# A change to a kernel

A Trainium2 kernel in Tile for eight cores. Each change is traced through the code before it is run; then its result is given, and at the end why.

## The inputs

From the reference program:

~~~python
kernel_name = 'mk_flamingo_gated_d2_seqx_r4_5016f5'
~~~

The reference program's inputs, by name, type and shape, before any split over the cores:

~~~text
x: bfloat16 [8, 256, 512]
ctx_2048: bfloat16 [8, 256, 512]
g_xattn: bfloat16 [2]
g_ffn: bfloat16 [2]
L0_xattn_Wh: bfloat16 [4, 128, 128]
L0_xattn_wg_w: bfloat16 [512, 512]
L0_xattn_wo_w: bfloat16 [512, 512]
L0_xattn_gn_gamma: bfloat16 [512]
L0_xattn_gn_beta: bfloat16 [512]
L0_ffn_W_up: bfloat16 [512, 512]
L0_ffn_W_down: bfloat16 [512, 512]
L0_ffn_W_gate: bfloat16 [8, 512]
L0_ffn_W_expert: bfloat16 [512, 512]
L1_ffn_w_gate: bfloat16 [512, 64]
L1_ffn_w_shared_up: bfloat16 [512, 256]
L1_ffn_w_shared_down: bfloat16 [128, 512]
L1_ffn_w_up: bfloat16 [64, 512, 128]
L1_ffn_w_down: bfloat16 [64, 64, 512]
~~~

## The kernel

This version passes the check below.

~~~python
from contextlib import ExitStack
import ml_dtypes
import numpy as np
import concourse.bass as bass
from concourse import mybir
BF = mybir.dt.bfloat16
HF = mybir.dt.float16
F32 = mybir.dt.float32
ALU = mybir.AluOpType
ACT = mybir.ActivationFunctionType
AX = mybir.AxisListType
NC8 = [list(range(8))]
D = 512
NE = 64
NPAIR = 33
SC = float(1.0 / np.sqrt(32.0))
def input_shard_spec():
    return {"x": (None, ("core_a", "core_b", "hbm"), None)}
def _tables():
    S, H = 256, 4
    gam = 1.0 - 2.0 ** (-5.0 - np.arange(H, dtype=np.float64))
    idx = np.arange(S, dtype=np.float64)
    expo = idx[None, :] - idx[:, None]
    Dm = np.where(expo[None] <= 0, gam[:, None, None] ** expo[None], 0.0)
    Dn = Dm / np.sqrt(Dm.sum(-1))[:, None, :]
    Dn = Dn / np.sqrt(128.0)
    dn = np.zeros((8, 128, 256), np.float32)
    for c in range(8):
        dn[c] = Dn[:, 32 * c : 32 * c + 32, :].reshape(128, 256)
    pre = np.zeros((8, 4, 2, 8, 256), np.float32)
    b = np.arange(8)
    for c in range(8):
        for half in range(2):
            bp = 4 * half + np.arange(4)
            for R in range(8):
                m = (bp[:, None] < b[None, :]) | ((bp[:, None] == b[None, :]) & (R < c))
                pre[c, :, half, R, :] = np.repeat(m.astype(np.float32), 32, axis=1)
    p = np.arange(128)
    tri = ((p[:, None] < p[None, :]) & (p[:, None] // 32 == p[None, :] // 32)).astype(np.float32)
    bind = (p[:, None] // 32 == np.arange(4)[None, :]).astype(np.float32)
    return dn, pre, tri, bind
def kernel(tc, ins, outs):
    nc = tc.nc
    V, S, G, PE, SY = nc.vector, nc.scalar, nc.gpsimd, nc.tensor, nc.sync
    dn, pre, tri, bind = _tables()
    bf = ml_dtypes.bfloat16
    dn_d = nc.inline_tensor(dn, name="dn_tab")
    pre_d = nc.inline_tensor(pre.astype(bf), name="pre_tab")
    cst_d = nc.inline_tensor(np.concatenate([np.eye(128, dtype=np.float32), tri, bind], axis=1).astype(bf), name="cst_tab")
    idh_d = nc.inline_tensor(np.eye(128, dtype=np.float16), name="idh_tab")
    pid = nc.sync.partition_id()
    S.preload_act_table_set("natural_log_exp_and_others")
    with ExitStack() as st:
        pool = st.enter_context(tc.sbuf_pool(name="sb", bufs=1))
        work = st.enter_context(tc.sbuf_pool(name="wk", bufs=2))
        ps = st.enter_context(tc.psum_pool(name="ps", bufs=4))
        psu = st.enter_context(tc.psum_pool(name="psu", bufs=2))
        acc = st.enter_context(tc.psum_pool(name="acc", bufs=1))
        dram = st.enter_context(tc.tile_pool(name="dr", bufs=1, space=bass.MemoryType.DRAM))
        stA = st.enter_context(ExitStack())
        pa_ = stA.enter_context(tc.sbuf_pool(name="sba", bufs=1))
        def bank(dt=F32, n=512, name="bk"):
            return ps.tile([128, n], dt, name=name, tag="bk")
        def evac2(out, in_, n):
            V.tensor_copy(out[:, 0 : n // 2], in_[:, 0 : n // 2])
            S.copy(out[:, n // 2 : n], in_[:, n // 2 : n])
        cst = pool.tile([128, 260], BF, name="cst")
        idh = pool.tile([128, 128], HF, name="idh")
        xb = pa_.tile([128, 2, D], BF, name="xb")
        ctx = pa_.tile([128, 16, D], BF, name="ctx")
        wh = pa_.tile([128, 4, 128], BF, name="wh")
        wg = pa_.tile([128, 4, D], BF, name="wg")
        wo = pa_.tile([128, 4, D], BF, name="wo")
        wup = pa_.tile([128, 4, D], BF, name="wup")
        wdn = pa_.tile([128, 4, D], BF, name="wdn")
        wex = pa_.tile([128, 4, D], BF, name="wex")
        wgt = pa_.tile([8, D], BF, name="wgt")
        cown = pool.tile([128, 2, D], BF, name="cown")
        dnm = pa_.tile([128, 256], F32, name="dnm")
        prem = pool.tile([4, 2, 8, 256], BF, name="prem")
        gam = pa_.tile([128, D], BF, name="gam")
        bet = pa_.tile([128, D], BF, name="bet")
        gates = pool.tile([128, 4], BF, name="gates")
        wgate1 = pool.tile([128, 4, NE], BF, name="wgate1")
        wsu = pool.tile([128, 4, 256], BF, name="wsu")
        wup1 = pool.tile([128, NE, 4, 128], BF, name="wup1")
        def ktile(w):
            return w[:, :].rearrange("(k p) d -> p k d", p=128)
        def bcast(v, n):
            return v[:].rearrange("(o n) -> o n", o=1).to_broadcast([128, n])
        SY.dma_start(out=xb[:], in_=ins["x"][:, :, :].rearrange("b j d -> (b j) d").rearrange("(t p) d -> p t d", p=128))
        SY.dma_start(out=idh[:], in_=idh_d[:, :])
        SY.dma_start(out=cst[:], in_=cst_d[:, :])
        SY.dma_start(out=wh[:], in_=ins["L0_xattn_Wh"][:, :, :].rearrange("h d e -> d h e"))
        cf = ins["ctx_2048"][:, :, :].rearrange("b s d -> (b s) d").rearrange("(q p) d -> p q d", p=128)
        for i in range(4):
            SY.dma_start(out=ctx[:, 4 * i : 4 * i + 4, :], in_=cf[:, 4 * i : 4 * i + 4, :])
        SY.dma_start(out=dnm[:], in_=dn_d[bass.ds(pid, 1), :, :].rearrange("o p t -> (o p) t"))
        SY.dma_start(out=wg[:], in_=ktile(ins["L0_xattn_wg_w"]))
        SY.dma_start(out=gam[:], in_=bcast(ins["L0_xattn_gn_gamma"], D))
        SY.dma_start(out=bet[:], in_=bcast(ins["L0_xattn_gn_beta"], D))
        SY.dma_start(out=gates[:, 0:2], in_=bcast(ins["g_xattn"], 2))
        SY.dma_start(out=gates[:, 2:4], in_=bcast(ins["g_ffn"], 2))
        SY.dma_start(out=wo[:], in_=ktile(ins["L0_xattn_wo_w"]))
        SY.dma_start(out=wup[:], in_=ktile(ins["L0_ffn_W_up"]))
        SY.dma_start(out=wdn[:], in_=ktile(ins["L0_ffn_W_down"]))
        SY.dma_start(out=wex[:], in_=ktile(ins["L0_ffn_W_expert"]))
        SY.dma_start(out=wgt[:], in_=ins["L0_ffn_W_gate"][:, :])
        for T in range(2):
            SY.dma_start(out=cown[:, T, :], in_=ins["ctx_2048"][4 * T : 4 * T + 4, bass.ds(pid * 32, 32), :])
        SY.dma_start(out=wgate1[:], in_=ins["L1_ffn_w_gate"][:, :].rearrange("(p k) e -> p k e", k=4))
        SY.dma_start(out=prem[:], in_=pre_d[bass.ds(pid, 1), :, :, :, :].rearrange("o b h r t -> (o b) h r t"))
        SY.dma_start(out=wsu[:], in_=ins["L1_ffn_w_shared_up"][:, :].rearrange("(p k) e -> p k e", k=4))
        upv = ins["L1_ffn_w_up"][:, :, :].rearrange("e (p k) h -> p e k h", k=4)
        for i in range(8):
            SY.dma_start(out=wup1[:, 8 * i : 8 * i + 8, :, :], in_=upv[:, 8 * i : 8 * i + 8, :, :])
        ident = cst[:, 0:128]
        trim = cst[:, 128:256]
        bindm = cst[:, 256:260]
        nhalf = pool.tile([128, 2], F32, name="nhalf")
        G.memset(nhalf[:], -0.5)
        ecst = pool.tile([128, NE], F32, name="ecst")
        G.memset(ecst[:], float(np.e))
        epsl = pool.tile([128, 2], F32, name="epsl")
        G.memset(epsl[:, 0:1], 1e-5)
        G.memset(epsl[:, 1:2], 1e-3)
        tg = pool.tile([128, 4], F32, name="tg")
        V.tensor_scalar(out=tg[:], in0=gates[:], scalar1=2.0, scalar2=80.0, op0=ALU.mult, op1=ALU.min)
        S.activation(out=tg[:], in_=tg[:], func=ACT.Exp)
        V.tensor_scalar(out=tg[:], in0=tg[:], scalar1=1.0, scalar2=None, op0=ALU.add)
        V.reciprocal(out=tg[:], in_=tg[:])
        V.tensor_scalar(out=tg[:], in0=tg[:], scalar1=-2.0, scalar2=1.0, op0=ALU.mult, op1=ALU.add)
        def ln_stats(src, eps_col, name, pool_pow=False):
            st6 = work.tile([128, 6], F32, name=name + "s")
            mv = work.tile([128, 2], F32, name=name + "m")
            rs = work.tile([128, 1], F32, name=name + "r")
            V.bn_stats(out=st6[:], in_=src)
            V.bn_aggr(out=mv[:], in_=st6[:])
            if pool_pow:
                V.tensor_scalar(out=rs[:], in0=mv[:, 1:2], scalar1=epsl[:, eps_col : eps_col + 1], scalar2=None, op0=ALU.add)
                G.tensor_tensor(out=rs[:], in0=rs[:], in1=nhalf[:, 0:1], op=ALU.pow)
            else:
                S.activation(out=rs[:], in_=mv[:, 1:2], func=ACT.Ln, bias=epsl[:, eps_col : eps_col + 1])
                S.activation(out=rs[:], in_=rs[:], func=ACT.Exp, scale=-0.5)
            return mv, rs
        def layernorm(src, out, name, pool_pow=False):
            mv, rs = ln_stats(src, 0, name, pool_pow)
            V.tensor_scalar(out=out, in0=src, scalar1=mv[:, 0:1], scalar2=rs[:], op0=ALU.subtract, op1=ALU.mult)
        def transpose_tile(src, dst, strided=False, name="ptt"):
            pt = bank(HF, 1024, name)
            for k in range(4):
                a = src[:, k::4] if strided else src[:, k * 128 : (k + 1) * 128]
                PE.transpose(out=pt[:, k * 128 : k * 128 + 128], in_=a, identity=idh[:])
            evac2(dst.rearrange("p k t -> p (k t)"), pt, 512)
        xf = pa_.tile([128, 2, D], F32, name="xf")
        xT1 = pa_.tile([128, 2, 4, 128], HF, name="xT1")
        for T in range(2):
            xn1 = work.tile([128, D], HF, name="xn")
            layernorm(xb[:, T, :], xn1[:], "l1")
            transpose_tile(xn1, xT1[:, T])
        G.tensor_copy(xf[:], xb[:])
        pw = bank(BF, 1024, "pw")
        whT = pa_.tile([128, 4, 128], BF, name="whT")
        for h in range(4):
            PE.transpose(out=pw[:, h * 128 : h * 128 + 128], in_=wh[:, h, :], identity=ident)
        evac2(whT[:].rearrange("p h e -> p (h e)"), pw, 512)
        pm = bank()
        mh = pa_.tile([128, 4, 128], BF, name="mh")
        for h in range(4):
            PE.matmul(out=pm[:, h * 128 : h * 128 + 128], lhsT=whT[:, h, :], rhs=whT[:, h, :], start=True, stop=True)
        evac2(mh[:].rearrange("p h e -> p (h e)"), pm, 512)
        qT = pa_.tile([128, 4, 256], BF, name="qT")
        for T in range(2):
            pq = bank()
            for h in range(4):
                PE.matmul(out=pq[:, h * 128 : h * 128 + 128], lhsT=mh[:, h, :], rhs=xT1[:, T, h, :], start=True, stop=True)
            V.tensor_copy(qT[:, 0:2, T * 128 : T * 128 + 128], pq[:, 0:256].rearrange("p (h t) -> p h t", h=2))
            S.copy(qT[:, 2:4, T * 128 : T * 128 + 128], pq[:, 256:512].rearrange("p (h t) -> p h t", h=2))
        ctxT = pa_.tile([128, 4, 8, 256], BF, name="ctxT")
        psc = acc.tile([128, 256], F32, name="psc", tag="y0")
        def scores(b):
            for h in range(4):
                PE.matmul(
                    out=psc[32 * h : 32 * h + 32, :], lhsT=qT[:, h, b * 32 : b * 32 + 32], rhs=ctxT[:, h, b, :],
                    start=b == 0, stop=b == 7, tile_position=(0, 32 * h),
                )
        for b in range(8):
            pt = bank(BF, 1024, "ptc")
            for h in range(4):
                for th in range(2):
                    PE.transpose(
                        out=pt[:, h * 256 + th * 128 : h * 256 + th * 128 + 128],
                        in_=ctx[:, 2 * b + th, h * 128 : h * 128 + 128], identity=ident,
                    )
            V.tensor_copy(ctxT[:, 0:2, b, :], pt[:, 0:512].rearrange("p (h t) -> p h t", h=2))
            S.copy(ctxT[:, 2:4, b, :], pt[:, 512:1024].rearrange("p (h t) -> p h t", h=2))
            if b:
                scores(b - 1)
        scores(7)
        am = pa_.tile([128, 256], F32, name="am")
        am1 = pa_.tile([128, 256], F32, name="am1")
        ab = pa_.tile([128, 256], BF, name="ab")
        V.tensor_tensor(out=am[:], in0=psc[:], in1=dnm[:], op=ALU.mult)
        V.tensor_scalar(out=am1[:], in0=am[:], scalar1=1.0, scalar2=None, op0=ALU.max)
        V.scalar_tensor_tensor(out=ab[:], in0=am[:], scalar=-1.0, in1=am1[:], op0=ALU.mult, op1=ALU.max)
        Wg_ = pa_.tile([128, 2, D], HF, name="Wg_")
        Wb_ = pa_.tile([128, 2, D], HF, name="Wb_")
        for T in range(2):
            pg = bank()
            for k in range(4):
                PE.matmul(out=pg[:], lhsT=xT1[:, T, k, :], rhs=wg[:, k, :], start=k == 0, stop=k == 3)
            wr = work.tile([128, D], HF, name="wr")
            S.activation(out=wr[:], in_=pg[:], func=ACT.Relu)
            G.tensor_tensor(out=Wg_[:, T, :], in0=wr[:], in1=gam[:], op=ALU.mult)
            G.tensor_tensor(out=Wb_[:, T, :], in0=wr[:], in1=bet[:], op=ALU.mult)
        pa = bank(BF, 1024, "pa")
        for th in range(2):
            PE.transpose(out=pa[:, th * 128 : th * 128 + 128], in_=ab[:, th * 128 : th * 128 + 128], identity=ident)
        aT = pa_.tile([128, 2, 128], BF, name="aT")
        evac2(aT[:].rearrange("p a b -> p (a b)"), pa, 256)
        oT = pa_.tile([128, 2, 4, 128], BF, name="oT")
        for T in range(2):
            po = bank()
            for h in range(4):
                for b in range(4):
                    for th in range(2):
                        PE.matmul(
                            out=po[:, h * 128 + b * 32 : h * 128 + b * 32 + 32],
                            lhsT=ctx[:, 2 * (4 * T + b) + th, h * 128 : h * 128 + 128], rhs=aT[:, th, h * 32 : h * 32 + 32],
                            start=th == 0, stop=th == 1,
                        )
            evac2(oT[:, T].rearrange("p h t -> p (h t)"), po, 512)
        wyT = pa_.tile([128, 2, 4, 128], HF, name="wyT")
        x1 = pa_.tile([128, 2, D], F32, name="x1")
        for T in range(2):
            pO = bank()
            for h in range(4):
                PE.matmul(out=pO[:, h * 128 : h * 128 + 128], lhsT=oT[:, T, h, :], rhs=wh[:, h, :], start=True, stop=True)
            mvo, rso = ln_stats(pO[:], 1, "lo")
            z = work.tile([128, D], F32, name="z")
            V.scalar_tensor_tensor(out=z[:], in0=pO[:], scalar=mvo[:, 0:1], in1=Wg_[:, T, :], op0=ALU.subtract, op1=ALU.mult)
            wy = work.tile([128, D], HF, name="xn")
            V.scalar_tensor_tensor(out=wy[:], in0=z[:], scalar=rso[:], in1=Wb_[:, T, :], op0=ALU.mult, op1=ALU.add)
            transpose_tile(wy, wyT[:, T])
        for T in range(2):
            p_ = bank()
            for k in range(4):
                PE.matmul(out=p_[:], lhsT=wyT[:, T, k, :], rhs=wo[:, k, :], start=k == 0, stop=k == 3)
            V.scalar_tensor_tensor(out=x1[:, T, :], in0=p_[:], scalar=tg[:, 0:1], in1=xf[:, T, :], op0=ALU.mult, op1=ALU.add)
        wupT = pa_.tile([128, 4, D], BF, name="wupT")
        wdnT = pa_.tile([128, 4, D], BF, name="wdnT")
        for src, dst in ((wup, wupT), (wdn, wdnT)):
            for kk in range(2):
                pt = bank(BF, 1024, "ptw")
                for k2 in range(2):
                    for o in range(4):
                        PE.transpose(
                            out=pt[:, k2 * 512 + o * 128 : k2 * 512 + o * 128 + 128],
                            in_=src[:, o, (2 * kk + k2) * 128 : (2 * kk + k2) * 128 + 128], identity=ident,
                        )
                evac2(dst[:, 2 * kk : 2 * kk + 2, :].rearrange("p k o -> p (k o)"), pt, 1024)
        wgtT = pa_.tile([128, 4, 8], BF, name="wgtT")
        pt = bank(BF, 1024, "ptg")
        for k in range(4):
            PE.transpose(out=pt[:, k * 8 : k * 8 + 8], in_=wgt[:, k * 128 : k * 128 + 128], identity=ident[0:8, 0:8])
        S.copy(wgtT[:].rearrange("p k e -> p (k e)"), pt[:, 0:32])
        v1 = pool.tile([128, 4, 8, 33], BF, name="v1")
        G.memset(v1[:, :, :, 32:33], 1.0)
        pt = bank(BF, 1024, "ptv")
        for k in range(4):
            for T in range(2):
                PE.transpose(out=pt[:, k * 256 + T * 128 : k * 256 + T * 128 + 128], in_=cown[:, T, k * 128 : k * 128 + 128], identity=ident)
        for k in range(4):
            S.copy(v1[:, k, :, 0:32], pt[:, k * 256 : k * 256 + 256].rearrange("p (g c) -> p g c", g=8))
        xT2 = pa_.tile([128, 2, 4, 128], HF, name="xT2")
        uT = pa_.tile([128, 2, 4, 128], HF, name="uT")
        x2 = pool.tile([128, 2, D], F32, name="x2")
        qb = pool.tile([128, 2, D], HF, name="qb")
        for T in range(2):
            xn2 = work.tile([128, D], HF, name="xn")
            layernorm(x1[:, T, :], xn2[:], "l2")
            transpose_tile(xn2, xT2[:, T])
        for T in range(2):
            pl = bank()
            for k in range(4):
                PE.matmul(out=pl[:, 0:8], lhsT=xT2[:, T, k, :], rhs=wgtT[:, k, :], start=k == 0, stop=k == 3)
            t8 = work.tile([128, 8], F32, name="t8")
            V.max(out=t8[:], in_=pl[:, 0:8])
            e2 = work.tile([128, 1], F32, name="e2")
            V.tensor_tensor(out=e2[:], in0=t8[:, 1:2], in1=t8[:, 0:1], op=ALU.subtract)
            S.activation(out=e2[:], in_=e2[:], func=ACT.Exp)
            r1 = work.tile([128, 1], F32, name="r1")
            V.tensor_scalar(out=r1[:], in0=e2[:], scalar1=1.0, scalar2=None, op0=ALU.add)
            V.reciprocal(out=r1[:], in_=r1[:])
            rw = work.tile([128, 1], F32, name="rw")
            V.scalar_tensor_tensor(out=rw[:], in0=e2[:], scalar=r1[:], in1=r1[:], op0=ALU.mult, op1=ALU.add)
            V.tensor_tensor(out=rw[:], in0=rw[:], in1=tg[:, 2:3], op=ALU.mult)
            pu = bank()
            for o in range(4):
                for k in range(4):
                    PE.matmul(out=pu[:, o * 128 : o * 128 + 128], lhsT=wupT[:, k, o * 128 : o * 128 + 128], rhs=xT2[:, T, k, :], start=k == 0, stop=k == 3)
            pe_ = bank()
            for k in range(4):
                PE.matmul(out=pe_[:], lhsT=xT2[:, T, k, :], rhs=wex[:, k, :], start=k == 0, stop=k == 3)
            ud = uT[:, T].rearrange("p k t -> p (k t)")
            V.tensor_scalar(out=ud[:, 0:256], in0=pu[:, 0:256], scalar1=0.0, scalar2=None, op0=ALU.max)
            S.activation(out=ud[:, 256:512], in_=pu[:, 256:512], func=ACT.Relu)
            V.scalar_tensor_tensor(out=x1[:, T, :], in0=pe_[:], scalar=rw[:], in1=x1[:, T, :], op0=ALU.mult, op1=ALU.add)
            pd = bank()
            for k in range(4):
                PE.matmul(out=pd[:], lhsT=uT[:, T, k, :], rhs=wdnT[:, k, :], start=k == 0, stop=k == 3)
            V.scalar_tensor_tensor(out=x2[:, T, :], in0=pd[:], scalar=tg[:, 2:3], in1=x1[:, T, :], op0=ALU.mult, op1=ALU.add)
            layernorm(x2[:, T, :], qb[:, T, :], "l3")
        stA.close()
        pb_ = st.enter_context(tc.sbuf_pool(name="sbb", bufs=1, reuse_waits="tile"))
        wdn1 = pb_.tile([128, NPAIR, D], BF, name="wdn1")
        SY.dma_start(out=wdn1[:, 32, :], in_=ins["L1_ffn_w_shared_down"][:, :])
        dnv = ins["L1_ffn_w_down"][:, :, :].rearrange("(j e2) h d -> (e2 h) j d", e2=2)
        for i in range(4):
            SY.dma_start(out=wdn1[:, 8 * i : 8 * i + 8, :], in_=dnv[:, 8 * i : 8 * i + 8, :])
        rT = pb_.tile([128, 2, 4, 128], HF, name="rT")
        x3 = pb_.tile([128, 2, D], F32, name="x3")
        xT4 = pb_.tile([128, 2, 4, 128], HF, name="xT4")
        every = [pb_.tile([4, 8, NE], BF, name="every%d" % T) for T in range(2)]
        gt = [pb_.tile([128, 32, 128], BF, name="gt%d" % T) for T in range(2)]
        hT = [pb_.tile([128, NPAIR, 128], BF, name="hT%d" % T) for T in range(2)]
        fin = [pb_.tile([128, 8, D], BF, name="fin%d" % T) for T in range(2)]
        def attention(T):
            pr = [bank(name="pr%d" % i) for i in range(2)]
            for g4 in range(4):
                sl = slice(32 * g4, 32 * g4 + 32)
                pT = work.tile([128, 4, D], BF, name="pT")
                for nt in range(4):
                    pk = psu.tile([128, 512], F32, name="pk", tag="up")
                    PE.matmul(out=pk[:], lhsT=cown[sl, T, nt * 128 : nt * 128 + 128], rhs=qb[sl, T, :], start=True, stop=True, tile_position=(32 * g4, 0))
                    S.activation(out=pT[:, nt, :], in_=pk[:], func=ACT.Exp, scale=SC)
                for mt in range(4):
                    o = (mt % 2) * 132 + g4 * 33
                    for nt in range(4):
                        PE.matmul(out=pr[mt // 2][:, o : o + 33], lhsT=pT[:, nt, mt * 128 : mt * 128 + 128], rhs=v1[:, nt, 4 * T + g4, :], start=nt == 0, stop=nt == 3)
            for i in range(2):
                prv = pr[i][:, 0:264].rearrange("p (m c) -> p m c", c=33)
                rc = work.tile([128, 8], F32, name="rc")
                V.reciprocal(out=rc[:], in_=prv[:, :, 32])
                V.tensor_tensor(
                    out=rT[:, T, 2 * i : 2 * i + 2, :].rearrange("p m (g c) -> p (m g) c", c=32), in0=prv[:, :, 0:32],
                    in1=rc[:].rearrange("p (m o) -> p m o", o=1).to_broadcast([128, 8, 32]), op=ALU.mult,
                )
            pt = bank(HF, 1024, "ptr")
            for mt in range(4):
                PE.transpose(out=pt[:, mt * 128 : mt * 128 + 128], in_=rT[:, T, mt, :], identity=idh[:])
            V.scalar_tensor_tensor(out=x3[:, T, :], in0=pt[:, 0:512], scalar=tg[:, 1:2], in1=x2[:, T, :], op0=ALU.mult, op1=ALU.add)
            xn4 = work.tile([128, D], HF, name="xn")
            layernorm(x3[:, T, :], xn4[:], "l4", pool_pow=T == 1)
            transpose_tile(xn4, xT4[:, T], strided=True)
        def routing(T):
            pl = bank()
            for k in range(4):
                PE.matmul(out=pl[:, 0:NE], lhsT=xT4[:, T, k, :], rhs=wgate1[:, k, :], start=k == 0, stop=k == 3)
            lgt = work.tile([128, NE], F32, name="lgt")
            V.tensor_copy(lgt[:], pl[:, 0:NE])
            m8 = work.tile([128, 8], F32, name="m8")
            sel = work.tile([128, NE], BF, name="sel")
            V.max(out=m8[:], in_=lgt[:])
            V.tensor_scalar(out=sel[:], in0=lgt[:], scalar1=m8[:, 5:6], scalar2=None, op0=ALU.is_ge)
            pc = bank()
            PE.matmul(out=pc[0:4, 0:NE], lhsT=bindm, rhs=sel[:], start=True, stop=True)
            cnt = work.tile([4, NE], BF, name="cnt")
            V.tensor_copy(cnt[:], pc[0:4, 0:NE])
            with tc.collective(replica_groups=NC8, shared_outs=[every[T][:]], sems=1) as cc:
                (recv,) = cc.sems
                cc.remote_dma_broadcast_einops(every[T][:], cnt[:], remote_sem=recv, repeat="R p f -> S p R f")
                cc.wait_inc(recv, 16, acquire=[every[T][:]])
            sg = work.tile([128, NE], F32, name="sg")
            if T == 0:
                S.activation(out=sg[:], in_=lgt[:], func=ACT.Exp, scale=-1.0)
            else:
                V.tensor_scalar(out=sg[:], in0=lgt[:], scalar1=-1.0, scalar2=None, op0=ALU.mult)
                G.tensor_tensor(out=sg[:], in0=ecst[:], in1=sg[:], op=ALU.pow)
            V.tensor_scalar(out=sg[:], in0=sg[:], scalar1=1.0, scalar2=None, op0=ALU.add)
            V.reciprocal(out=sg[:], in_=sg[:])
            V.tensor_tensor(out=sg[:], in0=sg[:], in1=sel[:], op=ALU.mult)
            sw = work.tile([128, 1], F32, name="sw")
            V.reduce_sum(out=sw[:], in_=sg[:], axis=AX.X)
            V.reciprocal(out=sw[:], in_=sw[:])
            V.tensor_scalar(out=sg[:], in0=sg[:], scalar1=sw[:], scalar2=None, op0=ALU.mult)
            pp = bank()
            PE.matmul(out=pp[:, 0:NE], lhsT=trim, rhs=sel[:], start=True, stop=False)
            for half in range(T + 1):
                for R in range(8):
                    PE.matmul(
                        out=pp[:, 0:NE], lhsT=prem[:, half, R, T * 128 : T * 128 + 128], rhs=every[half][:, R, :],
                        start=False, stop=half == T and R == 7,
                    )
            wt = work.tile([128, NE], BF, name="wt")
            V.scalar_tensor_tensor(out=wt[:], in0=pp[:, 0:NE], scalar=256.0, in1=sg[:], op0=ALU.is_lt, op1=ALU.mult)
            pt = bank(BF, 1024, "ptw2")
            PE.transpose(out=pt[0:NE, 0:128], in_=wt[:], identity=ident)
            wT = work.tile([NE, 128], BF, name="wT")
            V.tensor_copy(wT[:], pt[0:NE, 0:128])
            wTd = dram.tile([NE, 128], BF, name="wTd%d" % T)
            SY.dma_start(out=wTd[:], in_=wT[:])
            wTv = wTd[:].rearrange("(j e2) t -> e2 j t", e2=2)
            for q in range(2):
                for e2_ in range(2):
                    SY.dma_start(
                        out=gt[T][64 * e2_ : 64 * e2_ + 64, 16 * q : 16 * q + 16, :],
                        in_=wTv[e2_ : e2_ + 1, 16 * q : 16 * q + 16, :].to_broadcast([64, 16, 128]),
                    )
        def moe_up(T):
            pu = psu.tile([128, 512], F32, name="pk", tag="up")
            for half in range(2):
                for k in range(4):
                    PE.matmul(out=pu[:, half * 128 : half * 128 + 128], lhsT=wsu[:, k, 128 * half : 128 * half + 128], rhs=xT4[:, T, k, :], start=k == 0, stop=k == 3)
            sgt = work.tile([128, 512], BF, name="sgt")
            S.activation(out=sgt[:, 0:128], in_=pu[:, 128:256], func=ACT.Silu)
            V.tensor_tensor(out=hT[T][:, 32, :], in0=sgt[:, 0:128], in1=pu[:, 0:128], op=ALU.mult)
            for jj in range(8):
                hs = hT[T][:, 4 * jj : 4 * jj + 4, :].rearrange("p j t -> p (j t)")
                for par in range(2):
                    lo = slice(64 * par, 64 * par + 64)
                    pu = psu.tile([128, 512], F32, name="pk", tag="up")
                    for a in range(4):
                        e = 2 * (4 * jj + a) + par
                        for k in range(4):
                            PE.matmul(out=pu[:, a * 128 : a * 128 + 128], lhsT=wup1[:, e, k, :], rhs=xT4[:, T, k, :], start=k == 0, stop=k == 3)
                    sgt = work.tile([128, 512], BF, name="sgt")
                    S.activation(out=sgt[lo, :], in_=pu[0:64, :], func=ACT.Silu)
                    V.tensor_tensor(out=hs[lo, :], in0=sgt[lo, :], in1=pu[64:128, :], op=ALU.mult)
                gs = gt[T][:, 4 * jj : 4 * jj + 4, :].rearrange("p j t -> p (j t)")
                G.tensor_tensor(out=hs, in0=hs, in1=gs, op=ALU.mult)
        def moe_down(T):
            yo = pb_.tile([128, D], BF, name="yo%d" % T)
            py = acc.tile([128, D], F32, name="py", tag="y%d" % T)
            order = [32] + list(range(32))
            for n_, j in enumerate(order):
                PE.matmul(out=py[:], lhsT=hT[T][:, j, :], rhs=wdn1[:, j, :], start=n_ == 0, stop=n_ == 32)
            V.scalar_tensor_tensor(out=yo[:], in0=py[:], scalar=tg[:, 3:4], in1=x3[:, T, :], op0=ALU.mult, op1=ALU.add)
            with tc.collective(replica_groups=NC8, shared_outs=[fin[T][:]], sems=1) as cc:
                (recv,) = cc.sems
                cc.remote_dma_broadcast_einops(fin[T][:], yo[:], remote_sem=recv, repeat="R p f -> S p R f")
                cc.wait_inc(recv, 16, acquire=[fin[T][:]])
            ov = outs[0][:, :, :].rearrange("(t b) (r j) d -> t b j r d", t=2, r=8)
            for b in range(4):
                SY.dma_start(out=ov[T, b], in_=fin[T][32 * b : 32 * b + 32, :, :])
        attention(0)
        routing(0)
        attention(1)
        routing(1)
        moe_up(0)
        moe_down(0)
        moe_up(1)
        moe_down(1)
~~~

## The check

Each version is built for the chip and then run in the instruction-level simulator with its race detector on. The run must end, and the outputs must be finite and agree with the reference within bounds. A version can fail by a data race, a semaphore race, a deadlock, NaN or inf, wrong values, a read of memory that it has not written, or a refusal by the build. The simulator fills memory that was never written with NaN and refuses most reads of bytes that still belong to an earlier tile. Tile gives a tile its slot at its first write; tiles of one tag take their slots in the order in which the code first writes them, while other ready work may be reordered; a deadlock over slots is found when the kernel is built.

## Change 1, to the kernel above

~~~diff
--- before.py
+++ after.py
@@ -13,6 +13,8 @@
 D = 512
 NE = 64
 NPAIR = 33
+NTANH = 3
+GUARD_ENGINES = (mybir.EngineType.PE, mybir.EngineType.Activation, mybir.EngineType.DVE)
 SC = float(1.0 / np.sqrt(32.0))
 def input_shard_spec():
     return {"x": (None, ("core_a", "core_b", "hbm"), None)}
@@ -64,6 +66,12 @@
         def evac2(out, in_, n):
             V.tensor_copy(out[:, 0 : n // 2], in_[:, 0 : n // 2])
             S.copy(out[:, n // 2 : n], in_[:, n // 2 : n])
+        warm = pool.tile([128, D], BF, name="warm")
+        V.memset(warm[:], 0.0)
+        def warm_up(n):
+            pw_ = bank(name="pwarm")
+            for _ in range(n):
+                PE.matmul(out=pw_[:], lhsT=warm[:, 0:128], rhs=warm[:], start=True, stop=True)
         cst = pool.tile([128, 260], BF, name="cst")
         idh = pool.tile([128, 128], HF, name="idh")
         xb = pa_.tile([128, 2, D], BF, name="xb")
@@ -119,8 +127,9 @@
         bindm = cst[:, 256:260]
         nhalf = pool.tile([128, 2], F32, name="nhalf")
         G.memset(nhalf[:], -0.5)
-        ecst = pool.tile([128, NE], F32, name="ecst")
-        G.memset(ecst[:], float(np.e))
+        one4 = pool.tile([4, 1], BF, name="one4")
+        G.memset(one4[:], 1.0)
+        warm_up(9)
         epsl = pool.tile([128, 2], F32, name="epsl")
         G.memset(epsl[:, 0:1], 1e-5)
         G.memset(epsl[:, 1:2], 1e-3)
@@ -230,23 +239,6 @@
                             start=th == 0, stop=th == 1,
                         )
             evac2(oT[:, T].rearrange("p h t -> p (h t)"), po, 512)
-        wyT = pa_.tile([128, 2, 4, 128], HF, name="wyT")
-        x1 = pa_.tile([128, 2, D], F32, name="x1")
-        for T in range(2):
-            pO = bank()
-            for h in range(4):
-                PE.matmul(out=pO[:, h * 128 : h * 128 + 128], lhsT=oT[:, T, h, :], rhs=wh[:, h, :], start=True, stop=True)
-            mvo, rso = ln_stats(pO[:], 1, "lo")
-            z = work.tile([128, D], F32, name="z")
-            V.scalar_tensor_tensor(out=z[:], in0=pO[:], scalar=mvo[:, 0:1], in1=Wg_[:, T, :], op0=ALU.subtract, op1=ALU.mult)
-            wy = work.tile([128, D], HF, name="xn")
-            V.scalar_tensor_tensor(out=wy[:], in0=z[:], scalar=rso[:], in1=Wb_[:, T, :], op0=ALU.mult, op1=ALU.add)
-            transpose_tile(wy, wyT[:, T])
-        for T in range(2):
-            p_ = bank()
-            for k in range(4):
-                PE.matmul(out=p_[:], lhsT=wyT[:, T, k, :], rhs=wo[:, k, :], start=k == 0, stop=k == 3)
-            V.scalar_tensor_tensor(out=x1[:, T, :], in0=p_[:], scalar=tg[:, 0:1], in1=xf[:, T, :], op0=ALU.mult, op1=ALU.add)
         wupT = pa_.tile([128, 4, D], BF, name="wupT")
         wdnT = pa_.tile([128, 4, D], BF, name="wdnT")
         for src, dst in ((wup, wupT), (wdn, wdnT)):
@@ -272,6 +264,39 @@
                 PE.transpose(out=pt[:, k * 256 + T * 128 : k * 256 + T * 128 + 128], in_=cown[:, T, k * 128 : k * 128 + 128], identity=ident)
         for k in range(4):
             S.copy(v1[:, k, :, 0:32], pt[:, k * 256 : k * 256 + 256].rearrange("p (g c) -> p g c", g=8))
+        kmax = pool.tile([4, 2], F32, name="kmax")
+        for T in range(2):
+            sq = work.tile([128, D], BF, name="sq")
+            G.tensor_tensor(out=sq[:], in0=cown[:, T, :], in1=cown[:, T, :], op=ALU.mult)
+            pn = bank()
+            PE.matmul(out=pn[0:4, :], lhsT=bindm, rhs=sq[:], start=True, stop=True)
+            V.reduce_max(out=kmax[:, T : T + 1], in_=pn[0:4, :], axis=AX.X)
+        wyT = pa_.tile([128, 2, 4, 128], HF, name="wyT")
+        x1 = pa_.tile([128, 2, D], F32, name="x1")
+        pOs = []
+        for T in range(2):
+            pO = bank()
+            pOs.append(pO)
+            for h in range(4):
+                PE.matmul(out=pO[:, h * 128 : h * 128 + 128], lhsT=oT[:, T, h, :], rhs=wh[:, h, :], start=True, stop=True)
+        wys = []
+        for T in range(2):
+            mvo, rso = ln_stats(pOs[T][:], 1, "lo")
+            nmr = work.tile([128, 1], F32, name="nmr")
+            V.scalar_tensor_tensor(out=nmr[:], in0=mvo[:, 0:1], scalar=-1.0, in1=rso[:], op0=ALU.mult, op1=ALU.mult)
+            z = work.tile([128, D], HF, name="z")
+            S.activation(out=z[:], in_=pOs[T][:], func=ACT.Identity, scale=rso[:], bias=nmr[:])
+            wy = work.tile([128, D], HF, name="xn")
+            V.tensor_tensor(out=z[:], in0=z[:], in1=Wg_[:, T, :], op=ALU.mult)
+            V.tensor_tensor(out=wy[:], in0=z[:], in1=Wb_[:, T, :], op=ALU.add)
+            wys.append(wy)
+        for T in range(2):
+            transpose_tile(wys[T], wyT[:, T])
+        for T in range(2):
+            p_ = bank()
+            for k in range(4):
+                PE.matmul(out=p_[:], lhsT=wyT[:, T, k, :], rhs=wo[:, k, :], start=k == 0, stop=k == 3)
+            V.scalar_tensor_tensor(out=x1[:, T, :], in0=p_[:], scalar=tg[:, 0:1], in1=xf[:, T, :], op0=ALU.mult, op1=ALU.add)
         xT2 = pa_.tile([128, 2, 4, 128], HF, name="xT2")
         uT = pa_.tile([128, 2, 4, 128], HF, name="uT")
         x2 = pool.tile([128, 2, D], F32, name="x2")
@@ -310,7 +335,8 @@
             for k in range(4):
                 PE.matmul(out=pd[:], lhsT=uT[:, T, k, :], rhs=wdnT[:, k, :], start=k == 0, stop=k == 3)
             V.scalar_tensor_tensor(out=x2[:, T, :], in0=pd[:], scalar=tg[:, 2:3], in1=x1[:, T, :], op0=ALU.mult, op1=ALU.add)
-            layernorm(x2[:, T, :], qb[:, T, :], "l3")
+            layernorm(x2[:, T, :], qb[:, T, :], "l3", pool_pow=T == 1)
+        S.preload_act_table_set("exp_and_others")
         stA.close()
         pb_ = st.enter_context(tc.sbuf_pool(name="sbb", bufs=1, reuse_waits="tile"))
         wdn1 = pb_.tile([128, NPAIR, D], BF, name="wdn1")
@@ -325,19 +351,20 @@
         gt = [pb_.tile([128, 32, 128], BF, name="gt%d" % T) for T in range(2)]
         hT = [pb_.tile([128, NPAIR, 128], BF, name="hT%d" % T) for T in range(2)]
         fin = [pb_.tile([128, 8, D], BF, name="fin%d" % T) for T in range(2)]
-        def attention(T):
-            pr = [bank(name="pr%d" % i) for i in range(2)]
-            for g4 in range(4):
-                sl = slice(32 * g4, 32 * g4 + 32)
-                pT = work.tile([128, 4, D], BF, name="pT")
-                for nt in range(4):
-                    pk = psu.tile([128, 512], F32, name="pk", tag="up")
-                    PE.matmul(out=pk[:], lhsT=cown[sl, T, nt * 128 : nt * 128 + 128], rhs=qb[sl, T, :], start=True, stop=True, tile_position=(32 * g4, 0))
-                    S.activation(out=pT[:, nt, :], in_=pk[:], func=ACT.Exp, scale=SC)
-                for mt in range(4):
-                    o = (mt % 2) * 132 + g4 * 33
-                    for nt in range(4):
-                        PE.matmul(out=pr[mt // 2][:, o : o + 33], lhsT=pT[:, nt, mt * 128 : mt * 128 + 128], rhs=v1[:, nt, 4 * T + g4, :], start=nt == 0, stop=nt == 3)
+        flags = pool.tile([1, 2], mybir.dt.int32, name="flags")
+        def score_bound(T):
+            sq = work.tile([128, D], BF, name="sq")
+            V.tensor_tensor(out=sq[:], in0=qb[:, T, :], in1=qb[:, T, :], op=ALU.mult)
+            pn = bank()
+            PE.matmul(out=pn[0:4, :], lhsT=bindm, rhs=sq[:], start=True, stop=True)
+            qm = work.tile([4, 2], F32, name="qm")
+            V.reduce_max(out=qm[:, 0:1], in_=pn[0:4, :], axis=AX.X)
+            pr_ = work.tile([4, 1], BF, name="prd")
+            V.tensor_tensor(out=pr_[:], in0=qm[:, 0:1], in1=kmax[:, T : T + 1], op=ALU.mult)
+            pf = bank()
+            PE.matmul(out=pf[0:1, 0:1], lhsT=pr_[:], rhs=one4[:], start=True, stop=True)
+            V.tensor_scalar(out=flags[:, T : T + 1], in0=pf[0:1, 0:1], scalar1=4900.0 * 32.0, scalar2=None, op0=ALU.is_gt)
+        def normalise(T, pr):
             for i in range(2):
                 prv = pr[i][:, 0:264].rearrange("p (m c) -> p m c", c=33)
                 rc = work.tile([128, 8], F32, name="rc")
@@ -346,12 +373,46 @@
                     out=rT[:, T, 2 * i : 2 * i + 2, :].rearrange("p m (g c) -> p (m g) c", c=32), in0=prv[:, :, 0:32],
                     in1=rc[:].rearrange("p (m o) -> p m o", o=1).to_broadcast([128, 8, 32]), op=ALU.mult,
                 )
+        def attend(T, true_max):
+            pr = [acc.tile([128, 512], F32, name="pr%d" % i, tag="y%d" % i) for i in range(2)]
+            for g4 in range(4):
+                sl = slice(32 * g4, 32 * g4 + 32)
+                nmb = None
+                if true_max:
+                    nmb = work.tile([128, 4, 128], BF, name="nmb", bufs=1)
+                    for mt in range(4):
+                        pq = bank()
+                        PE.matmul(out=pq[:], lhsT=qb[sl, T, mt * 128 : mt * 128 + 128], rhs=cown[sl, T, :], start=True, stop=True, tile_position=(32 * g4, 0))
+                        mx = work.tile([128, 1], F32, name="mx")
+                        V.reduce_max(out=mx[:], in_=pq[:], axis=AX.X)
+                        V.tensor_scalar(out=mx[:], in0=mx[:], scalar1=-1.0, scalar2=None, op0=ALU.mult)
+                        V.tensor_copy(nmb[:, mt, :], mx[:].to_broadcast([128, 128]))
+                pT = work.tile([128, 4, D], BF, name="pT")
+                for nt in range(4):
+                    pk = bank(name="pk")
+                    PE.matmul(out=pk[:], lhsT=cown[sl, T, nt * 128 : nt * 128 + 128], rhs=qb[sl, T, :], start=True, stop=not true_max, tile_position=(32 * g4, 0))
+                    if true_max:
+                        for mt in range(4):
+                            PE.matmul(out=pk[:, mt * 128 : mt * 128 + 128], lhsT=nmb[:, mt, :], rhs=ident, start=False, stop=mt == 3)
+                    S.activation(out=pT[:, nt, :], in_=pk[:], func=ACT.Exp, scale=SC)
+                for mt in range(4):
+                    o = (mt % 2) * 132 + g4 * 33
+                    for nt in range(4):
+                        PE.matmul(out=pr[mt // 2][:, o : o + 33], lhsT=pT[:, nt, mt * 128 : mt * 128 + 128], rhs=v1[:, nt, 4 * T + g4, :], start=nt == 0, stop=nt == 3)
+            normalise(T, pr)
+        def guard(T):
+            rv = nc.values_load(flags[0:1, T : T + 1], engines=GUARD_ENGINES, min_val=0, max_val=1)
+            with tc.If(rv > 0):
+                attend(T, True)
+        for T in range(2):
+            score_bound(T)
+        def after_attention(T):
             pt = bank(HF, 1024, "ptr")
             for mt in range(4):
                 PE.transpose(out=pt[:, mt * 128 : mt * 128 + 128], in_=rT[:, T, mt, :], identity=idh[:])
             V.scalar_tensor_tensor(out=x3[:, T, :], in0=pt[:, 0:512], scalar=tg[:, 1:2], in1=x2[:, T, :], op0=ALU.mult, op1=ALU.add)
             xn4 = work.tile([128, D], HF, name="xn")
-            layernorm(x3[:, T, :], xn4[:], "l4", pool_pow=T == 1)
+            layernorm(x3[:, T, :], xn4[:], "l4", pool_pow=True)
             transpose_tile(xn4, xT4[:, T], strided=True)
         def routing(T):
             pl = bank()
@@ -372,18 +433,14 @@
                 cc.remote_dma_broadcast_einops(every[T][:], cnt[:], remote_sem=recv, repeat="R p f -> S p R f")
                 cc.wait_inc(recv, 16, acquire=[every[T][:]])
             sg = work.tile([128, NE], F32, name="sg")
-            if T == 0:
-                S.activation(out=sg[:], in_=lgt[:], func=ACT.Exp, scale=-1.0)
-            else:
-                V.tensor_scalar(out=sg[:], in0=lgt[:], scalar1=-1.0, scalar2=None, op0=ALU.mult)
-                G.tensor_tensor(out=sg[:], in0=ecst[:], in1=sg[:], op=ALU.pow)
-            V.tensor_scalar(out=sg[:], in0=sg[:], scalar1=1.0, scalar2=None, op0=ALU.add)
-            V.reciprocal(out=sg[:], in_=sg[:])
-            V.tensor_tensor(out=sg[:], in0=sg[:], in1=sel[:], op=ALU.mult)
+            S.activation(out=sg[:], in_=lgt[:], func=ACT.Tanh, scale=0.5)
+            V.scalar_tensor_tensor(out=sg[:], in0=sg[:], scalar=1.0, in1=sel[:], op0=ALU.add, op1=ALU.mult)
             sw = work.tile([128, 1], F32, name="sw")
             V.reduce_sum(out=sw[:], in_=sg[:], axis=AX.X)
             V.reciprocal(out=sw[:], in_=sw[:])
             V.tensor_scalar(out=sg[:], in0=sg[:], scalar1=sw[:], scalar2=None, op0=ALU.mult)
+            return sel, sg
+        def routing_b(T, sel, sg):
             pp = bank()
             PE.matmul(out=pp[:, 0:NE], lhsT=trim, rhs=sel[:], start=True, stop=False)
             for half in range(T + 1):
@@ -407,28 +464,39 @@
                         out=gt[T][64 * e2_ : 64 * e2_ + 64, 16 * q : 16 * q + 16, :],
                         in_=wTv[e2_ : e2_ + 1, 16 * q : 16 * q + 16, :].to_broadcast([64, 16, 128]),
                     )
-        def moe_up(T):
-            pu = psu.tile([128, 512], F32, name="pk", tag="up")
+        nup = [0]
+        def up_bank():
+            nup[0] += 1
+            return psu.tile([128, 512], F32, name="pu", tag="up") if nup[0] % 2 else bank(name="pu")
+        def gated(T, hs, g_, v_, lo, n, tanh_):
+            if tanh_:
+                th = work.tile([128, 512], F32, name="th")
+                S.activation(out=th[lo, 0:n], in_=g_, func=ACT.Tanh, scale=0.5)
+                V.scalar_tensor_tensor(out=th[lo, 0:n], in0=th[lo, 0:n], scalar=1.0, in1=g_, op0=ALU.add, op1=ALU.mult)
+                V.scalar_tensor_tensor(out=hs, in0=th[lo, 0:n], scalar=0.5, in1=v_, op0=ALU.mult, op1=ALU.mult)
+            else:
+                sgt = work.tile([128, 512], BF, name="sgt")
+                S.activation(out=sgt[lo, 0:n], in_=g_, func=ACT.Silu)
+                V.tensor_tensor(out=hs, in0=sgt[lo, 0:n], in1=v_, op=ALU.mult)
+        def up_shared(T):
+            pu = up_bank()
             for half in range(2):
                 for k in range(4):
                     PE.matmul(out=pu[:, half * 128 : half * 128 + 128], lhsT=wsu[:, k, 128 * half : 128 * half + 128], rhs=xT4[:, T, k, :], start=k == 0, stop=k == 3)
-            sgt = work.tile([128, 512], BF, name="sgt")
-            S.activation(out=sgt[:, 0:128], in_=pu[:, 128:256], func=ACT.Silu)
-            V.tensor_tensor(out=hT[T][:, 32, :], in0=sgt[:, 0:128], in1=pu[:, 0:128], op=ALU.mult)
-            for jj in range(8):
-                hs = hT[T][:, 4 * jj : 4 * jj + 4, :].rearrange("p j t -> p (j t)")
-                for par in range(2):
-                    lo = slice(64 * par, 64 * par + 64)
-                    pu = psu.tile([128, 512], F32, name="pk", tag="up")
-                    for a in range(4):
-                        e = 2 * (4 * jj + a) + par
-                        for k in range(4):
-                            PE.matmul(out=pu[:, a * 128 : a * 128 + 128], lhsT=wup1[:, e, k, :], rhs=xT4[:, T, k, :], start=k == 0, stop=k == 3)
-                    sgt = work.tile([128, 512], BF, name="sgt")
-                    S.activation(out=sgt[lo, :], in_=pu[0:64, :], func=ACT.Silu)
-                    V.tensor_tensor(out=hs[lo, :], in0=sgt[lo, :], in1=pu[64:128, :], op=ALU.mult)
-                gs = gt[T][:, 4 * jj : 4 * jj + 4, :].rearrange("p j t -> p (j t)")
-                G.tensor_tensor(out=hs, in0=hs, in1=gs, op=ALU.mult)
+            gated(T, hT[T][:, 32, :], pu[:, 128:256], pu[:, 0:128], slice(0, 128), 128, False)
+        def up_block(T, jj, tanh_):
+            hs = hT[T][:, 4 * jj : 4 * jj + 4, :].rearrange("p j t -> p (j t)")
+            for par in range(2):
+                lo = slice(64 * par, 64 * par + 64)
+                pu = up_bank()
+                for a in range(4):
+                    e = 2 * (4 * jj + a) + par
+                    for k in range(4):
+                        PE.matmul(out=pu[:, a * 128 : a * 128 + 128], lhsT=wup1[:, e, k, :], rhs=xT4[:, T, k, :], start=k == 0, stop=k == 3)
+                gated(T, hs[lo, :], pu[0:64, :], pu[64:128, :], lo, 512, tanh_)
+        def gate_block(T, jj):
+            hs = hT[T][:, 4 * jj : 4 * jj + 4, :].rearrange("p j t -> p (j t)")
+            G.tensor_tensor(out=hs, in0=hs, in1=gt[T][:, 4 * jj : 4 * jj + 4, :].rearrange("p j t -> p (j t)"), op=ALU.mult)
         def moe_down(T):
             yo = pb_.tile([128, D], BF, name="yo%d" % T)
             py = acc.tile([128, D], F32, name="py", tag="y%d" % T)
@@ -443,11 +511,26 @@
             ov = outs[0][:, :, :].rearrange("(t b) (r j) d -> t b j r d", t=2, r=8)
             for b in range(4):
                 SY.dma_start(out=ov[T, b], in_=fin[T][32 * b : 32 * b + 32, :, :])
-        attention(0)
-        routing(0)
-        attention(1)
-        routing(1)
-        moe_up(0)
+        attend(0, False)
+        guard(0)
+        after_attention(0)
+        ra = [routing(0)]
+        attend(1, False)
+        for jj in range(NTANH):
+            up_block(0, jj, True)
+        guard(1)
+        after_attention(1)
+        ra.append(routing(1))
+        routing_b(0, *ra[0])
+        up_shared(0)
+        for jj in range(NTANH, 8):
+            up_block(0, jj, False)
+        for jj in range(8):
+            gate_block(0, jj)
+        routing_b(1, *ra[1])
         moe_down(0)
-        moe_up(1)
+        up_shared(1)
+        for jj in range(8):
+            up_block(1, jj, False)
+            gate_block(1, jj)
         moe_down(1)
~~~

### Trace

1. The diff, hunk by hunk.
- Constants `NTANH` and `GUARD_ENGINES` (PE, Activation, DVE).
- `warm` (1024 B, pool `sb`), and `warm_up` using one `bk` bank.
- `ecst` becomes `one4`; `warm_up(9)` is called.
- The `wyT`/`x1` block moves below `v1`. It now holds two `pO` banks, and uses `nmr`, a HF `z` and an Identity activation.
- `kmax` is new, with `sq` and a `pn` bank.
- `l3` uses pow for T=1, and a table preload of `exp_and_others` follows.
- `flags` int32, `score_bound`, `normalise`, `attend` (tags `y0`/`y1` and `bk`), and `guard` with `tc.If`.
- `l4` always uses pow; routing uses Tanh and splits into `routing` and `routing_b`.
- `moe_up` splits into `up_shared`, `up_block`, `gate_block`; `up_bank` alternates `up` and `bk`.
- The top-level order changes.

2. Warm-up. `V.memset(warm[:], 0.0)` writes all 512 columns before any matmul reads them. The output is [128,512] fp32, 2048 bytes, exactly one bank. Nothing reads it, and the nine writes share one engine. Closed.

3. The moved output block. Are both `pO` banks safe while held? `bk` has four slots; the two `pO` tiles take two, and each is freed by its statistics and Identity reads. `wys` holds two `xn` tiles against `bufs=2`, and both exist before the first `transpose_tile`, which allocates no `xn`. Its `ptt` takes a free bank. No cycle forms.

4. Values there. `nmr` is (mean × -1) × rs, and Identity gives x·rs - mean·rs, the normalised value. Times `Wg_` plus `Wb_` equals the old formula. `scale=rso[:]` and `bias=nmr[:]` are [128,1] operands, which the Trainium skill's ScalarE page allows. The HF `z` holds normalised numbers of order one.

5. Score bound. `sq` [128,512] against `bindm` [128,4] gives `pn[0:4,:]`, squared column norms per 32-row group. `reduce_max` fills `kmax` columns 0 and 1 before `score_bound` reads them. `pr_` [4,1] with `one4` [4,1] gives a [1,1] sum on partition 0. The sum exceeds each group's product, so by Cauchy–Schwarz an unset flag bounds scaled scores at about 70, and exp(70) is finite in fp32 and bf16. The compare writes 0 or 1 as int32, within `min_val=0, max_val=1`.

6. The guard. Does the body use an engine absent from `GUARD_ENGINES`? `attend(T, True)` issues PE matmuls, Activation Exp, and DVE reductions, copies and `normalise`; no GpSimd or DMA appears. `rT` was already written by `attend(T, False)`, so a skipped branch leaves valid data. If taken, `nmb` with `ident` subtracts the row maximum at the right column, and the ratio is unchanged.

7. Accumulators `y0`/`y1`. The sequence on `y0` is `psc`, `pr0` of T=0, guarded `pr0`, `pr0` of T=1, its guarded one, then `py` of T=0. Each earlier tile's last reader (`am` or `normalise`) precedes the next first write and needs nothing from the later tile. `y1` is alike and ends with `py` of T=1. PSUM count: 4 + 2 + 2 = 8 banks. Within `pr`, groups run one after another on disjoint columns, so a later `start` clears no open group.

8. `up_bank`: odd calls take `up`, even calls `bk`. For T=0 the tanh blocks use calls 1 to 6, `up_shared` call 7, then ten more. Readers are ACT and DVE, which depend on no later bank. `routing(1)` takes `pl` and `pc`, `routing_b(0)` takes `pp` and `pt`; each is drained by DVE. No cycle.

9. `gated` legality. For par=1, `th[64:128]` is written from `pu[0:64]`, as the old Silu path crossed partitions. Each `scalar_tensor_tensor` has one SBUF and one PSUM tensor, satisfying the skill's one-PSUM-input rule. Values: (tanh(g/2)+1)·g·0.5·v is silu(g)·v.

10. Routing. (1 + tanh(x/2))·sel is twice sigmoid times sel, and normalisation cancels the two. `sel` and `sg` of T=0 live until `routing_b(0)`; `routing(1)` takes the second of two slots and no third write comes. `every[0]` is read after its `wait_inc` with acquire. `hT[0]` blocks 0 to 7 are all written before `gate_block`, and `gt[0]` by `routing_b(0)`; `moe_down(0)` follows.

11. Tables. After the preload, Exp, Tanh and Identity remain, and Ln does not return because `l4` uses pow. Silu lies outside the named anchor, but the skill states that a load is put before each activation that needs one.

12. Space, padded to 32 bytes. `sb`: 88640 (including 65536 for `wup1`, 1024 for `warm`). `wk`: 13248 × 2 + 1024 for `nmb` = 27520, `th` giving 4096 of it. `sbb`: 95744. Sum 211904 against 224 - 16 KiB = 212992: 1088 bytes remain.

13. The earlier phase: `sba` totals 98368. With all of `sb` and `wk` it makes 214528, 1536 above. But `pT` (8192), `th` (4096), `sgt` (2048) and `nmb` (1024) are first written after `stA.close()`. If slots are counted only from first write, this phase stays well below; if each pool keeps its whole extent, the build refuses. The printed lines do not show the pool layout. `nmb` carries its own `bufs=1`, consistent with a total fitted to the second phase.

14. Weighing. No dependency, value or legality fault was found. The riskiest new access is the conditional `attend(T, True)` rewriting `rT`, closed by the unconditional first `attend` and the three guard engines. The one open danger is space in the first phase, unproven from the lines. The forecast is a pass, with refusal for space as the main alternative.

Verdict before the run: it passes the check (chance of passing: 62 in 100).

### Result

The version was refused by the build.

~~~text
ValueError: Not enough space for pool "sba" with 96.0625 kb per partition, max_allocated=0 in MemoryType.SB. There was 94.40625 kb per partition left
Pool allocated at kernel.py:63
~~~

## Trying a fix

Step 13 named this fault. `sba` needs 96.0625 kb, 98368 bytes, and 94.40625 kb, 96672 bytes, is left: 1696 short, 160 more than counted. Giving the two `sq` tiles the slots of `wr`, whose last readers precede them, returns 2048 bytes without changing the work.

~~~diff
--- before.py
+++ after.py
@@ -267,5 +267,5 @@
         kmax = pool.tile([4, 2], F32, name="kmax")
         for T in range(2):
-            sq = work.tile([128, D], BF, name="sq")
+            sq = work.tile([128, D], BF, name="wr")
             G.tensor_tensor(out=sq[:], in0=cown[:, T, :], in1=cown[:, T, :], op=ALU.mult)
             pn = bank()
@@ -354,5 +354,5 @@
         flags = pool.tile([1, 2], mybir.dt.int32, name="flags")
         def score_bound(T):
-            sq = work.tile([128, D], BF, name="sq")
+            sq = work.tile([128, D], BF, name="wr")
             V.tensor_tensor(out=sq[:], in0=qb[:, T, :], in1=qb[:, T, :], op=ALU.mult)
             pn = bank()
~~~

Both kinds of tile take 1024 bytes, so dropping the separate pair frees 2048 and leaves 352 above what `sba` needs; `sbb` needs less. The order on the slots is two `wr`, then four `sq`, each freed by a product or matmul that needs no later tile, so no deadlock over slots forms. The main remaining risk is a second fault hidden by the refusal, most likely in the guarded branch. Chance of passing: 82 in 100.

The patched version passed the check.

The pass confirms that 2048 bytes off `wk` are enough; 212480 of 212832 remain in use before `stA.close()`. The patched version was not run on a chip. The patch cures the fault for the check and keeps the whole change. It gives up only the freedom to write the `kmax` squares before the products that read `wr`. Giving `th` slots in `pb_` would also return enough. Step 13 named the refusal only as one of two outcomes.

## Why change 1 failed

The rule, which the refusal and the pass bear out: a pool is placed as a whole, so `wk` is charged before `stA.close()` for every tag it will ever hold, including those first written afterwards. The code shows why: `work` stays open on `st` while `sba` and `sbb` take turns. What protected these lines was slack: the passing kernel needed 87776 + 22144 + 98368 = 208288 bytes. The change adds 864 net to `sb` and 5376 to `wk`.

On a chip. The build refuses this version, so no program exists and nothing reaches a chip.

The trace in hindsight. Step 13 went wrong, although it reached the place. It totalled `sba` correctly and put the sum "1536 above", then weighed against it that `pT`, `th`, `sgt` and `nmb` "are first written after `stA.close()`". It named both readings and left the choice open because "The printed lines do not show the pool layout". Step 14 then forecast a pass, which needs the false reading that a slot's first write also decides when its bytes are charged to the pool.

The printed code speaks against that. `work` is entered on `st` before `sba` and stays open, while `sba` alone has its own stack, `stA`, closed just before `sbb` opens; that is a layout of whole regions. Whole extents also fit the passing kernel, so they were a workable reading.

Step 13's remark that `nmb` suits "a total fitted to the second phase" ignored that both phases must fit. Against the limit implied by the message, step 12's 1088 bytes to spare are 928. Step 11 also slipped, without effect on the result: the only `ACT.Identity` stands before the preload, so it does not remain after it.

To carry over. When a change adds tiles to a pool that stays open across two phases, total every tag of that pool in both phases, including tags first written only in the later one. Put tiles used in one phase only into that phase's pool, or let tiles whose lives do not overlap share a tag, whose slots are as large as the largest of them.
